# Rescheduling of the last attention batch on the tensor, scalar and vector engines: output projection split into half-bank blocks, PSUM banks reassigned, first expert rows turned earlier

A Trainium2 kernel in raw Bass, reviewed for correctness before it was run.

## The reference

~~~python
import numpy as np
import jax
import jax.numpy as jnp
def _softmax(x, axis=-1):
    return jax.nn.softmax(x, axis=axis)
def _gelu(x):
    return jax.nn.gelu(x, approximate=True)
def _silu(x):
    return jax.nn.silu(x)
def _sigmoid(x):
    return jax.nn.sigmoid(x)
def _layernorm(x, axis=-1, eps=1e-05):
    m = jnp.mean(x, axis=axis, keepdims=True)
    v = jnp.var(x, axis=axis, keepdims=True)
    return (x - m) / jnp.sqrt(v + eps)
def _scatter_add(tgt, idx, src, axis=0):
    return tgt.at[idx].add(src)
def _segment_sum(src, seg, n):
    return jax.ops.segment_sum(src, seg, n)
kernel_name = 'mk_prb_d1_jaxref_r4_48e697'
def setup_inputs(seed: int=0):
    np.random.seed(seed)
    _w = jnp.asarray
    def _L0_attn_setup():
        import jax, jax.numpy as jnp
        import numpy as np
        B, N, D = (4, 1024, 256)
        H, F = (16, 128)
        HD = D // H
        key = jax.random.key(seed)
        k1, k2, k3, k4, k5 = jax.random.split(key, 5)
        x = jax.random.normal(k1, (B, N, D), dtype=jnp.float32)
        W_qkv = jax.random.normal(k2, (3 * D, D), dtype=jnp.float32) * np.sqrt(2.0 / D)
        proj = jax.random.normal(k3, (H, HD, F), dtype=jnp.float32) / np.sqrt(HD)
        W_out = jax.random.normal(k4, (D, D), dtype=jnp.float32) * np.sqrt(2.0 / D)
        b_out = jnp.zeros((D,), dtype=jnp.float32)
        return {'x': x, 'W_qkv': W_qkv, 'proj': proj, 'W_out': W_out, 'b_out': b_out}
    _L0_attn_in = _L0_attn_setup()
    def _L0_ffn_setup():
        import jax, jax.numpy as jnp
        import numpy as np
        from jax import lax
        D = 256
        H = 1024
        E = 8
        TOPK = 2
        key = jax.random.key(seed)
        ks = jax.random.split(key, 7)
        s = 0.02
        return {'x': jax.random.normal(ks[0], (2, 512, D), dtype=jnp.float32), 'W1': jax.random.normal(ks[1], (E, D, H), dtype=jnp.float32) * s, 'b1': jnp.zeros((E, H), dtype=jnp.float32), 'W2': jax.random.normal(ks[2], (E, H, D), dtype=jnp.float32) * s, 'b2': jnp.zeros((E, D), dtype=jnp.float32), 'Wr': jax.random.normal(ks[3], (D, E), dtype=jnp.float32) * s, 'br': jnp.zeros((E,), dtype=jnp.float32)}
    _L0_ffn_in = _L0_ffn_setup()
    _d = {'L0_attn_x': _L0_attn_in['x'], 'L0_attn_W_qkv': _L0_attn_in['W_qkv'], 'L0_attn_proj': _L0_attn_in['proj'], 'L0_attn_W_out': _L0_attn_in['W_out'], 'L0_attn_b_out': _L0_attn_in['b_out'], 'L0_ffn_W1': _L0_ffn_in['W1'], 'L0_ffn_b1': _L0_ffn_in['b1'], 'L0_ffn_W2': _L0_ffn_in['W2'], 'L0_ffn_b2': _L0_ffn_in['b2'], 'L0_ffn_Wr': _L0_ffn_in['Wr'], 'L0_ffn_br': _L0_ffn_in['br']}
    _x0 = _d['L0_attn_x']
    _d['L0_attn_x'] = jax.random.normal(jax.random.fold_in(jax.random.key(seed), 1), (8, 512, 256), dtype=_x0.dtype)
    del _x0
    return _d
def reference(L0_attn_x, L0_attn_W_qkv, L0_attn_proj, L0_attn_W_out, L0_attn_b_out, L0_ffn_W1, L0_ffn_b1, L0_ffn_W2, L0_ffn_b2, L0_ffn_Wr, L0_ffn_br):
    def _L0_attn_ref(x, W_qkv, proj, W_out, b_out):
        import jax, jax.numpy as jnp
        import numpy as np
        B, N, D = (4, 1024, 256)
        H, F = (16, 128)
        HD = D // H
        b, n, d = x.shape
        qkv = x @ W_qkv.T
        q, k, v = jnp.split(qkv, 3, axis=-1)
        reshp = lambda t: t.reshape(b, n, H, HD).transpose(0, 2, 1, 3)
        q, k, v = (reshp(q), reshp(k), reshp(v))
        q_p = jax.nn.elu(jnp.einsum('bhnd,hdf->bhnf', q, proj)) + 1.0
        k_p = jax.nn.elu(jnp.einsum('bhnd,hdf->bhnf', k, proj)) + 1.0
        kv = jnp.einsum('bhnf,bhnd->bhfd', k_p, v)
        attn = jnp.einsum('bhnf,bhfd->bhnd', q_p, kv)
        k_sum = k_p.sum(axis=2)
        z = 1.0 / (jnp.einsum('bhnf,bhf->bhn', q_p, k_sum) + 1e-08)
        attn = attn * z[..., None]
        attn = attn.transpose(0, 2, 1, 3).reshape(b, n, d)
        return attn @ W_out.T + b_out
    def _L0_ffn_ref(x, W1, b1, W2, b2, Wr, br):
        import jax, jax.numpy as jnp
        import numpy as np
        from jax import lax
        D = 256
        H = 1024
        E = 8
        TOPK = 2
        B, S, _ = x.shape
        xf = x.reshape(-1, D)
        logits = xf @ Wr + br
        topv, _ = lax.top_k(logits, TOPK)
        thresh = topv[:, TOPK - 1:TOPK]
        masked = jnp.where(logits >= thresh, logits, -jnp.inf)
        weights = jax.nn.softmax(masked, axis=-1)
        h = jax.nn.gelu(jnp.einsum('td,edh->eth', xf, W1) + b1[:, None, :], approximate=False)
        expert_out = jnp.einsum('eth,ehd->etd', h, W2) + b2[:, None, :]
        out = jnp.einsum('etd,te->td', expert_out, weights)
        return out.reshape(B, S, D)
    x = L0_attn_x
    xn = _layernorm(x, axis=-1)
    x = x + _L0_attn_ref(xn, L0_attn_W_qkv, L0_attn_proj, L0_attn_W_out, L0_attn_b_out) + _L0_ffn_ref(xn, L0_ffn_W1, L0_ffn_b1, L0_ffn_W2, L0_ffn_b2, L0_ffn_Wr, L0_ffn_br)
    return x
_drawn_inputs = setup_inputs
def setup_inputs(seed=0):
    import zlib
    import numpy as np
    out = dict(_drawn_inputs(seed))
    spreads = {'L0_attn_b_out': (0.0, 0.1),
     'L0_ffn_b1': (0.0, 0.319),
     'L0_ffn_b2': (0.0, 0.1),
     'L0_ffn_br': (0.0, 0.1)}
    factors = {'L0_attn_proj': 3.951}
    for name, (base, spread) in spreads.items():
        noise = np.random.default_rng([zlib.crc32(name.encode()), seed]).standard_normal(out[name].shape)
        drawn = base * np.exp(spread * noise) if base else spread * noise
        out[name] = jnp.asarray(drawn.astype(out[name].dtype))
    for name, factor in factors.items():
        out[name] = (out[name] * factor).astype(out[name].dtype)
    return out
~~~

## The kernel before

This version passed the check below.

Parts that the change does not touch are left out, as marked.

~~~python
import concourse.bass as bass
from concourse import mybir
F32 = mybir.dt.float32
F32R = mybir.dt.float32r
BF16 = mybir.dt.bfloat16
I32 = mybir.dt.int32
U32 = mybir.dt.uint32
ACT = mybir.ActivationFunctionType
ALU = mybir.AluOpType
AX_X = mybir.AxisListType.X
P = 128
NB, NTOK, D = 8, 512, 256
TOKENS = NB * NTOK
HEADS, HD, FEAT = 16, 16, 128
KT = D // P
NT = NTOK // P
E, HID = 8, 1024
MT = HID // P
T = 384
SUB = T // P
CAP = TOKENS + T
TT = -(-TOKENS // T)
FAR = 65536.0
THIRD = 21846
ROWW = 272
W_COL, TOK_COL = D, D + E
SKIP = E * CAP
EPS = 1e-5
QKVR = 3 * D + E
PAIRS = HEADS // 2
DOWN = 2.0 ** -16
EXP_BIAS = -1.0 - 16 * 0.6931471805599453
SROWS = 97
WARM = 25
C_ID, C_TRI, C_SLOT, C_TOK, C_PAD, C_EPS = 0, 128, 256, 288, 320, 323
C_T, C_LIM, C_OFF = 324, 336, 344
C_END = C_OFF + E * TT
def constants():
# ... lines 39 to 43 left out
    c[:, C_SLOT:C_SLOT + NT * E] = np.tile(np.arange(E) * CAP - SKIP, NT)
# ... lines 45 to 51 left out
def build(nc, x, w_in, proj, w_out, b_out, experts, b1, b2, br, consts, out):
    xg = nc.dram_tensor("xg", (E * CAP, ROWW), F32, kind="Internal").ap()
# ... lines 54 to 140 left out
    Sq = sb("Sq", [P, PAIRS, 512], F32R)
    win = sb_at("win", [P, KT, QKVR], F32, r_qp)
    wout = sb_at("wout", [P, KT, D], F32, r_qp + 6208)
    praw = sb_at("praw", [P, HEADS, FEAT], F32, r_qp + 8256)
    phi = sb_at("phi", [P, HEADS, FEAT], F32R, r_qp + 16448)
    KB = 1024
    wh = [sb_at("wh0", [P, 4096], F32R, r_kp), sb_at("wh1", [P, 4096], F32R, r_qp)]
    wl = [sb_at("wl0", [P, 4096], F32R, r_kp + 16 * KB), sb_at("wl1", [P, 4096], F32R, r_qp + 16 * KB)]
    wraw = sb_at("wraw", [P, 4096], F32, r_sk)
    gxh = sb_at("gxh", [P, KT, T], F32R, r_xt)
    gxl = sb_at("gxl", [P, KT, T], F32R, r_xt + 3 * KB)
    grow = sb_at("grow", [P, SUB, ROWW], F32, r_xin)
    gblk = sb_at("gblk", [P, T // 32, KT, 32], F32, r_xin)
    gtok = sb_at("gtok", [P, SUB, E + 8], F32, r_xin + 3 * KB)
    gx32 = sb_at("gx32", [P, T // 32, KT, 32], F32, r_xin + 8 * KB)
    h32 = sb_at("h32", [P, MT, T], F32, r_wt)
    hh = sb_at("hh", [P, MT, T], F32R, r_qd)
    hl = sb_at("hl", [P, MT, T], F32R, r_qd + 12 * KB)
    assert r_xt - r_kp >= 32 * KB and r_sk - r_xt >= 7 * KB and r_qd - r_sk >= 16 * KB
    assert r_wo - r_wt >= 12 * KB and SUB * ROWW * 4 <= NT * D * 4 and place[0] - r_qd >= 24 * KB
    place[0] = r_xt + 6 * KB
    b1c = sb("b1c", [P, 2, MT], F32)
    wnext = sb("wnext", [P, SUB, E], F32)
    wcur = sb("wcur", [P, SUB, 1], F32)
    inext = sb("inext", [P, SUB], F32)
    icur = sb("icur", [P, SUB, 1], U32)
    assert place[0] <= r_sk
    ytmp = sb_at("ytmp", [P, SUB, D], F32, r_num)
    ysb = sb_at("ysb", [P, SUB, D], F32, r_num + 3 * KB)
    def bank(name):
        return nc.alloc_psum_tensor(name, [P, 512], F32)
    F = [bank(f"F{i}") for i in range(4)]
    WK = [bank(f"WK{i}") for i in range(2)]
    NUM, DEN = bank("NUM"), bank("DEN")
    T_BANK = [WK[0], NUM]
    QK_BANK = [NUM, WK[0], WK[1], WK[0]]
    V_BANK = [WK[1], NUM, DEN, NUM]
    KV, STATE, POS = DEN, WK[0], DEN
    ATT_BANK = [NUM, WK[0], WK[1], DEN]
    TOK_BANK = [WK[1], DEN, WK[0], NUM]
    AT_BANK = [WK[0], WK[1]]
    PROJ_BANK = [WK[1], NUM]
    ATT_LAST = [DEN, NUM, WK[0], WK[1]]
    TOK_LAST = [WK[1], NUM, WK[0], WK[1]]
    PROJ_LAST = [WK[1], WK[0]]
    COUNT = NUM
    Y_BANK = [NUM, DEN, WK[0]]
    sem = nc.alloc_semaphore
    s_cst = sem("s_cst")
    s_w = sem("s_w")
    s_br = sem("s_br")
    s_b1 = sem("s_b1")
    s_wo = sem("s_wo")
    s_zero = sem("s_zero")
    s_one = sem("s_one")
    s_ones = sem("s_ones")
    s_praw = sem("s_praw")
    s_warm = sem("s_warm")
    s_unit = sem("s_unit")
    s_wTh = sem("s_wTh")
    s_setup = sem("s_setup")
    s_stack = sem("s_stack")
    s_minus = sem("s_minus")
    x_ld = sem("x_ld")
    xres_ld = sem("xres_ld")
    xn_rdy = sem("xn_rdy")
    xn_first = sem("xn_first")
    xT_full = sem("xT_full")
    qk_full = sem("qk_full")
    v_full = sem("v_full")
    pos_full = sem("pos_full")
    pos_read = sem("pos_read")
    state_full = sem("state_full")
    proj_full = sem("proj_full")
    f_full = sem("f_full")
    exp_done = sem("exp_done")
    feat = sem("feat")
    kv_done = sem("kv_done")
    kv_rdy = sem("kv_rdy")
    state_rdy = sem("state_rdy")
    attn_done = sem("attn_done")
    att_rdy = sem("att_rdy")
    tok_full = sem("tok_full")
    rec_rdy = sem("rec_rdy")
    at_rdy = sem("at_rdy")
# ... lines 226 to 246 left out
    xres_rdy = sem("xres_rdy")
    o_rdy = sem("o_rdy")
    row_st = sem("row_st")
    tot_rdy = sem("tot_rdy")
# ... lines 251 to 266 left out
    gxh_rdy = sem("gxh_rdy")
    gxl_rdy = sem("gxl_rdy")
    h_full = sem("h_full")
    gelu = sem("gelu")
# ... lines 271 to 279 left out
    ROUTE_STEPS = 8
    NORM_STEPS, CUBE = 9, 0.375
    STEPS_AT = {19: (0, 1), 21: (2,), 23: (3, 4), 24: (5,), 25: (6,), 26: (7,), 29: (8,)}
    PIECES, PIECE = 4, 1024
    TURN = 2
    FIRST_ROWS_INC = 16 * 7
    ROWS_INC = 16 * 5
    STACK_INC = 16 * 12
    STACK_HALF = 16 * 6
    SENT_INC = 16 * NT * 2
    MORE_INC = 16 * NT * (E - 2)
# ... lines 291 to 304 left out
    def k_unit(u, first):
        if first and u < 8:
            return (u % 4) // 2, 2 * (u % 2) + u // 4
        return u // 4, u % 4
# ... lines 309 to 316 left out
    def _(sp):
# ... lines 318 to 333 left out
        def load_xres(b):
            sp.wait_ge(o_rdy, 2 * b + 2)
            sp.dma_start(xres[:, :, :], x_rows[b]).then_inc(xres_ld, 16)
        def stack_first_k():
# ... lines 338 to 362 left out
        def store_o(b):
            sp.wait_ge(o_rdy, 2 * b + 4)
            sp.dma_start(out_rows[b], o_sb[:, :, :]).then_inc(row_st, 16)
        load_x(1)
# ... lines 367 to 445 left out
    def _(pe):
# ... lines 447 to 485 left out
        def unit(b, u, first=False):
            wait(pe, feat, 32 * b + u - 3)
            if u < 16:
                if first and u == 0:
                    pe.wait_ge(sk_half, STACK_HALF)
                if u == (4 if first else 0):
# ... lines 492 to 499 left out
                    pe.wait_ge(sq_ld, STACK_INC * (b + 1))
                h = u - 16
                last = nc.tensor.matmul(F[h % 4][:, :], stacked_proj[0:SROWS, h, :], Sq[0:SROWS, place_of(h // 2), :],
                                        start=True, stop=True)
            last.then_inc(f_full, 1)
        def kv(b, n):
            for c in range(4):
                for j in range(4):
                    h = 4 * c + j
                    last = nc.tensor.matmul(KV[32 * j:32 * j + 32, c * P:(c + 1) * P], vext[:, n, h, :],
                                            kp[:, n % 2, h * FEAT:(h + 1) * FEAT],
                                            start=n == 0 and c == 0, stop=n == NT - 1, skip_group_check=True)
            last.then_inc(kv_done, 1)
        def state_T(b):
            for c in range(4):
                last = nc.tensor.transpose(STATE[:, c * P:(c + 1) * P], kv_sb[:, c * P:(c + 1) * P], ident)
            last.then_inc(state_full, 1)
        def attend(b, c, banks=ATT_BANK):
            if c == 3:
                pe.wait_ge(feat, 32 * b + 32)
            for j in range(4):
                h = 4 * c + j
                last = nc.tensor.matmul(banks[c][32 * j:32 * j + 32, :], st_w[:, h, :], qp[:, h, :],
                                        start=True, stop=True)
            last.then_inc(attn_done, 1)
        def to_tokens(b, n, banks=TOK_BANK):
            if n == 0:
                pe.wait_ge(att_rdy, 4 * b + 4)
            for c in range(4):
                last = nc.tensor.transpose(banks[n][:, c * P:(c + 1) * P], att_sb[:, c, n * P:(n + 1) * P], ident)
            last.then_inc(tok_full, 1)
        def to_heads(b, g):
            if g == 0:
                pe.wait_ge(at_rdy, 4 * b + 4)
            for n in range(NT):
                last = nc.tensor.matmul(AT_BANK[g][:, n * P:(n + 1) * P], at[:, n, g * P:(g + 1) * P], ident,
                                        start=n == 0, stop=n == NT - 1, is_transpose=True, skip_group_check=True)
            last.then_inc(at_full, 1)
        def heads_rest(b, g):
            pe.wait_ge(ath_rdy, 2 * b + g + 1)
            nc.tensor.matmul(AT_BANK[g][:, :], minus[:, :], ath[:, g, :], start=False, stop=True,
                             skip_group_check=True).then_inc(atr_full, 1)
        def project(b, i, banks=PROJ_BANK):
            if i == 0:
                pe.wait_ge(atl_rdy, 2 * b + 2)
            for n in range(2):
                tok = slice((2 * i + n) * P, (2 * i + n + 1) * P)
                for g in range(2):
                    last = mm3(banks[i][:, n * D:(n + 1) * D], ath[:, g, tok], atl[:, g, tok],
                               WOh[:, g, :], WOl[:, g, :], g == 0, g == 1)
            last.then_inc(proj_full, 1)
        def first_rows_T():
            pe.wait_ge(grow_ld, FIRST_ROWS_INC)
            for k in range(KT):
                for s in range(SUB):
                    last = nc.tensor.transpose(WK[k][:, s * P:(s + 1) * P],
                                               grow[:, s, k * P:(k + 1) * P], ident)
            last.then_inc(gx_full, 1)
        def iteration(b, first=False):
            for u in range(32):
                if not (first and u < 4):
                    unit(b, u, first)
                if first and u == 7:
                    prefix(0)
                if u == 0 and not first:
                    wait(pe, o_rdy, 2 * b - 1)
                    attend(b - 1, 2)
                if u == 1 and not first:
                    pe.wait_ge(pos_read, b + 1)
                    attend(b - 1, 3)
                if u == 2 and not first:
                    pe.wait_ge(att_rdy, 4 * b - 2)
                    tokens_T(b + 1, 0)
                    pe.wait_ge(o_rdy, 2 * b)
                    tokens_T(b + 1, 1)
                if u == 5 and not first:
                    to_tokens(b - 1, 0)
                    to_tokens(b - 1, 1)
                    pe.wait_ge(xtl_rdy, 2 * b + 3)
                    to_tokens(b - 1, 2)
                if u == 5:
                    qk_group(b + 1, 0)
                if u == 9:
                    if not first:
                        pe.wait_ge(at_rdy, 4 * b - 3)
                    v_logits(b + 1, 0)
                if u == 10:
                    if first:
                        pe.wait_ge(pos_read, 1)
                    else:
                        pe.wait_ge(at_rdy, 4 * b - 2)
                    kv(b, 0)
                if u == 11:
                    kv(b, 1)
                    qk_rest(b + 1, 0)
                if u == 13:
# ... lines 596 to 602 left out
                if u == 17:
                    kv(b, 2)
                if u == 18:
                    qk_rest(b + 1, 1)
                if u == 19:
                    kv(b, 3)
                if u == 20:
                    if not first:
# ... lines 611 to 628 left out
                if u == 27:
# ... lines 630 to 635 left out
                    qk_group(b + 1, 3)
                if u == 28 and not first:
                    heads_rest(b - 1, 1)
                if u == 29:
                    pe.wait_ge(v_rdy, NT * b + 8)
                    attend(b, 0)
                if u == 30:
                    qk_rest(b + 1, 3)
                    if not first:
                        project(b - 1, 0)
                    prefix(b + 1)
                if u == 31:
                    if not first:
                        pe.wait_ge(att_rdy, 4 * b + 1)
                        project(b - 1, 1)
                    pe.wait_ge(qkl_rdy, 4 * b + 8)
                    attend(b, 1)
        def keep_clock(bank):
            nc.tensor.matmul(bank[:, :], ones[:, :], ones[:, :].unsqueeze(1).to_broadcast([P, NT, P]),
                             start=True, stop=True)
        def final_iteration(b):
            for u in range(32):
                unit(b, u)
                if u == 2:
                    pe.wait_ge(o_rdy, 2 * b - 1)
                    attend(b - 1, 2)
                if u == 3:
                    pe.wait_ge(o_rdy, 2 * b)
                    pe.wait_ge(tot_rdy, 1)
                    nc.tensor.matmul(COUNT[:, 0:E], ones[:, :], totb[:, :],
                                     start=True, stop=True).then_inc(pos_full, 1)
                    pe.wait_ge(pos_read, b + 1)
                    attend(b - 1, 3)
                if u == 6:
                    to_tokens(b - 1, 0, TOK_LAST)
                    pe.wait_ge(pos_read, b + 2)
                    to_tokens(b - 1, 1, TOK_LAST)
                    to_tokens(b - 1, 2, TOK_LAST)
                if u == 7:
                    kv(b, 0)
                if u == 8:
                    pe.wait_ge(at_rdy, 4 * b - 3)
                    to_tokens(b - 1, 3, TOK_LAST)
                if u == 11:
                    kv(b, 1)
                    to_heads(b - 1, 0)
                    to_heads(b - 1, 1)
                if u == 14:
                    heads_rest(b - 1, 0)
                    heads_rest(b - 1, 1)
                if u == 15:
                    kv(b, 2)
                if u == 16:
                    project(b - 1, 0)
                if u in (17, 18, 25, 26):
                    keep_clock(WK[0])
                if u == 19:
                    kv(b, 3)
                if u == 20:
                    project(b - 1, 1)
                if u == 21:
                    pe.wait_ge(kv_rdy, b + 1)
                    state_T(b)
                if u == 24:
                    pe.wait_ge(state_rdy, b + 1)
                    attend(b, 0, ATT_LAST)
                if u == 27:
                    pe.wait_ge(o_rdy, 2 * b + 2)
                    first_rows_T()
                if u == 28:
                    attend(b, 1, ATT_LAST)
                if u == 29:
                    pe.wait_ge(att_rdy, 4 * b + 1)
                if u >= 29:
                    keep_clock(DEN)
                if u == 31:
                    pe.wait_ge(gxl_rdy, 1)
                    attend(b, 2, ATT_LAST)
        def first_tokens_T():
            for n in range(NT):
                if n < NT - 1:
                    pe.wait_ge(xn_first, n + 1)
                else:
                    pe.wait_ge(xn_rdy, 1)
                for k in range(KT):
                    last = nc.tensor.transpose(F[k][:, n * P:(n + 1) * P], xn[:, n, k * P:(k + 1) * P], ident)
                    if n == NT - 1:
                        last.then_inc(xT_full, 1)
        def first_k_groups():
            def term(i, k, w, t, first=False, last=False):
                return nc.tensor.matmul(QK_BANK[i][:, :], w[:, k, D + i * P:D + i * P + P], t[:, k, :],
                                        start=first, stop=last)
            pe.wait_ge(xth_rdy, 1)
            for i in range(2):
                term(i, 0, WTh, xTh, first=True)
            pe.wait_ge(s_setup, 1)
            for i in range(2):
                term(i, 0, WTl, xTh)
            pe.wait_ge(xth_rdy, 2)
            for i in range(2):
                term(i, 1, WTh, xTh)
                term(i, 1, WTl, xTh)
            pe.wait_ge(xtl_rdy, 1)
            for i in range(2):
                term(i, 0, WTh, xTl)
            pe.wait_ge(xtl_rdy, 2)
            for i in range(2):
                term(i, 1, WTh, xTl, last=True).then_inc(qk_full, 1)
        pe.wait_ge(s_warm, 1)
        for _ in range(WARM):
            nc.tensor.matmul(DEN[:, :], ones[:, :], ones[:, :].unsqueeze(1).to_broadcast([P, NT, P]),
                             start=True, stop=True)
        pe.wait_ge(s_cst, 16)
        first_tokens_T()
        first_k_groups()
        pe.wait_ge(s_minus, 1)
        qk_rest(0, 0)
        pe.wait_ge(s_setup, 3)
        v_logits(0, 0)
# ... lines 755 to 769 left out
        pe.wait_ge(v_rdy, NT)
        tokens_T(1, 0, DEN)
        tokens_T(1, 1)
        for u in range(2, 4):
# ... lines 774 to 784 left out
            for k in range(KT):
                last = mm3(F[m % 4][:, 0:n * P], w1[0][:, k, hid], w1[1][:, k, hid],
                           gxh[:, k, 0:n * P], gxl[:, k, 0:n * P], k == 0, k == KT - 1)
            last.then_inc(h_full, 1)
        def ffn2(g, w, s, chunks=range(MT), outputs=1):
            w2 = [t[w][:, 2048:4096].rearrange("p (m d) -> p m d", m=MT) for t in (wh, wl)]
            pe.wait_ge(y_rdy, SUB * g + s + 1)
            row = slice(s * P, (s + 1) * P)
            for m in chunks:
                if s == 0 and m % 2 == 0:
                    pe.wait_ge(hl_rdy, 4 + 4 * g + m // 2 + 1)
                last = mm3(Y_BANK[s][:, 0:D], hh[:, m, row], hl[:, m, row],
                           w2[0][:, m, :], w2[1][:, m, :], m == 0, m == MT - 1)
            if chunks[-1] == MT - 1:
                last.then_inc(y_full, outputs)
        def numbers(name):
            return [pe.alloc_register(f"{name}_{i}") for i in ("first", "full", "end")]
        NUMS = [numbers("even"), numbers("odd")]
        def load_numbers(e, w):
            _, (first, full, end) = nc.values_load_multi_w_load_instructions(
                tile_nums[0:1, bass.ds(e, 1), :], engines=(pe.engine,))
            for r, v in zip(NUMS[w], (first & 127, full & 127, end & 127)):
                pe.reg_mov(r, v)
        def tile(g, e, w, n=SUB):
            pe.wait_ge(w_rdy, e + 1)
            pe.wait_ge(gxl_rdy, g + 1)
            for m in range(MT):
                ffn1(g, w, m, n)
                if m == 3:
                    load_numbers(e + 1, 1 - w)
            late = (range(MT - 4, MT),) if n == SUB else (range(MT - 4, MT - 2), range(MT - 2, MT))
            for chunks in (range(MT - 4), *late):
                for s in range(2):
                    ffn2(g, w, s, chunks, outputs=SUB - n + 1 if s == n - 1 else 1)
            if n == SUB:
                ffn2(g, w, SUB - 1)
        def ffn1_last(m):
            if m < 4:
                pe.wait_ge(feat, 32 * NB - 3 + m)
            ffn1(0, 0, m)
        pe.sem_inc(y_full, SUB)
        pe.wait_ge(w1_rdy, 1)
        ffn1_last(0)
        attend(NB - 1, 3, ATT_LAST)
        for m in range(1, 4):
            ffn1_last(m)
        for n in range(NT):
            to_tokens(NB - 1, n)
        for m in range(4, 7):
            ffn1_last(m)
        for g in range(2):
            to_heads(NB - 1, g)
        ffn1_last(7)
        for g in range(2):
            heads_rest(NB - 1, g)
        pe.wait_ge(w_rdy, 1)
        ffn2(0, 0, 0, range(MT - 2))
        for i in range(2):
            project(NB - 1, i, PROJ_LAST)
        ffn2(0, 0, 0, range(MT - 2, MT))
        load_numbers(0, 0)
        ffn2(0, 0, 1)
        load_numbers(1, 1)
        pe.wait_ge(o_rdy, 2 * NB + 2)
        ffn2(0, 0, 2)
        def tiles(e, w, skip=0):
            first, full, end = [pe.snap(r) for r in NUMS[w]]
            with pe.If(first + skip < full):
                with pe.Fori(first + skip, full) as g:
                    tile(g, e, w)
            with pe.If(full < end):
                with pe.Fori(full, end) as g:
                    tile(g, e, w, n=SUB - 1)
        tiles(0, 0, skip=1)
        with pe.Fori(0, E // 2 - 1) as i:
            tiles(2 * i + 1, 1)
            tiles(2 * i + 2, 0)
        tiles(E - 1, 1)
    @block.scalar
    def _(act):
        A = nc.scalar.activation
        def weights_qkv_hi():
            act.wait_ge(s_w, 16)
            A(WTh[:, :, :], win[:, :, :], ACT.Copy).then_inc(s_wTh, 1)
        def projections_hi():
# ... lines 870 to 903 left out
        def at_lo(b, g):
            act.wait_ge(atr_full, 2 * b + g + 1)
            A(atl[:, g, :], AT_BANK[g][:, :], ACT.Copy).then_inc(atl_rdy, 1)
        def copy_att(b, c, banks=ATT_BANK):
            act.wait_ge(attn_done, 4 * b + c + 1)
            A(att_sb[:, c, :], banks[c][:, :], ACT.Identity, bias=cst[:, C_EPS:C_EPS + 1]).then_inc(att_rdy, 1)
        def copy_kv(b):
            act.wait_ge(kv_done, NT * b + NT)
# ... lines 912 to 917 left out
        def first_rows_hi():
            act.wait_ge(gx_full, 1)
            for k in range(KT):
                A(gxh[:, k, :], WK[k][:, 0:T], ACT.Copy).then_inc(gxh_rdy, 1)
        def rows_hi(g):
            act.wait_ge(gx_turned, g)
            for k in range(KT):
                A(gxh[:, k, :].rearrange("p (j b) -> p j b", b=32), gx32[:, :, k, :], ACT.Copy).then_inc(gxh_rdy, 1)
        def iteration(b, first=False):
            for u in range(32):
                if not (first and u < 4):
                    exp(b, u)
                if first and u == 6:
                    route(0)
                if u == 0 and not first:
                    copy_att(b - 1, 1)
                    copy_att(b - 1, 2)
# ... lines 935 to 943 left out
                    qk_lo(b + 1, 0)
                if u == 15:
                    qk_hi(b + 1, 1)
                if u == 19:
                    qk_lo(b + 1, 1)
                    v_copy(b + 1, 0)
                if u == 20:
                    copy_kv(b)
                    if not first:
                        at_hi(b - 1, 0)
                    qk_hi(b + 1, 2)
                    if not first:
                        at_lo(b - 1, 0)
                if u == 22:
                    qk_lo(b + 1, 2)
                if u == 23:
                    v_copy(b + 1, 1)
                if u == 25:
                    state(b)
                if u == 26:
                    v_copy(b + 1, 2)
                    v_copy(b + 1, 3)
                    if not first:
                        at_hi(b - 1, 1)
                if u == 27:
                    qk_hi(b + 1, 3)
                if u == 28:
                    route(b + 1)
                    if not first:
                        at_lo(b - 1, 1)
                if u == 29:
                    qk_lo(b + 1, 3)
                    copy_att(b, 0)
        def final_iteration(b):
            for u in range(32):
                exp(b, u)
                if u == 0:
                    copy_att(b - 1, 1)
                if u == 2:
                    copy_att(b - 1, 2)
                if u == 3:
                    copy_att(b - 1, 3)
                if u == 12:
                    at_hi(b - 1, 0)
                    at_hi(b - 1, 1)
                if u == 15:
                    at_lo(b - 1, 0)
                    at_lo(b - 1, 1)
                if u == 20:
                    copy_kv(b)
                if u == 22:
                    state(b)
                if u == 25:
                    copy_att(b, 0, ATT_LAST)
                if u == 28:
                    first_rows_hi()
                    copy_att(b, 1, ATT_LAST)
        def weights_hi(e, w, c):
            if c == 0:
                act.wait_ge(raw_ld, 32 * e + 16)
            cols = slice(c * PIECE, (c + 1) * PIECE)
            A(wh[w][:, cols], wraw[:, cols], ACT.Copy).then_inc(wh_rdy, 1)
        weights_qkv_hi()
        act.wait_ge(s_cst, 16)
        A(minus[:, :], ident, ACT.Copy, scale=-1.0).then_inc(s_minus, 1)
        for k in range(KT):
            tokens_hi(0, k, F[k])
        projections_hi()
        qk_hi(0, 0)
        qk_hi(0, 1)
        qk_lo(0, 0)
        qk_lo(0, 1)
        weights_out_hi()
        act.wait_ge(s_zero, 1)
        v_copy(0, 0)
        for n in range(1, NT):
            v_copy(0, n)
        qk_hi(0, 2)
        exp(0, 0)
        exp(0, 1)
        qk_lo(0, 2)
        qk_hi(0, 3)
        tokens_hi(1, 0, DEN)
        tokens_hi(1, 1)
        exp(0, 2)
        exp(0, 3)
        qk_lo(0, 3)
        iteration(0, first=True)
        with act.Fori(1, NB - 1) as b:
            iteration(b)
        final_iteration(NB - 1)
        def hidden(g, w, q):
            act.wait_ge(hl_rdy, 4 * g + q + 1)
            for m in (2 * q, 2 * q + 1):
                act.wait_ge(h_full, MT * g + m + 1)
                A(h32[:, m, :], F[m % 4][:, 0:T], ACT.Gelu, bias=b1c[:, w, m:m + 1]).then_inc(gelu, 1)
            if q == 0:
                act.wait_ge(y_full, SUB * g + SUB)
            act.wait_ge(gelu, 4 + MT * g + 2 * q + 2)
# ... lines 1043 to 1051 left out
        act.sem_inc(gelu, 4)
        copy_att(NB - 1, 2, ATT_LAST)
        copy_att(NB - 1, 3, ATT_LAST)
        act.wait_ge(b1_rdy, 1)
        hidden(0, 0, 0)
# ... lines 1057 to 1066 left out
        end_0 = act.value_load(counts_i[0:1, 1, 1:2], min_val=1, max_val=E * TT)
        act.wait_ge(o_rdy, 2 * NB + 2)
        act.dma_start(out_rows[NB - 1], o_sb[:, :, :]).then_inc(row_st, 16)
        load_raw = load_raw_on(act)
# ... lines 1071 to 1102 left out
    def _(dve):
        V = nc.vector
# ... lines 1105 to 1169 left out
        def norm_rows(b, lo, hi, in_blocks=False):
# ... lines 1171 to 1173 left out
            for n in range(lo, hi):
                last = V.tensor_scalar(xn[:, n, :], xin[:, n, :], mv[:, n, 0:1], rs[:, 1, n:n + 1],
                                       ALU.subtract, ALU.mult)
                if in_blocks and n < NT - 1:
                    last.then_inc(xn_first, 1)
            if hi == NT:
# ... lines 1180 to 1227 left out
        def features(b, u, first=False):
# ... lines 1229 to 1235 left out
            else:
                h = u - 16
                dst = qp[:, h, :]
                if h % 4 == 0:
                    wait(dve, attn_done, 4 * (b - 1) + h // 4 + 1)
            V.scalar_tensor_tensor(dst, F[u % 4][:, :], DOWN, e_ring[:, u % 4, :], ALU.max, ALU.min).then_inc(feat, 1)
        def reciprocals(b, n, banks=TOK_BANK):
            dve.wait_ge(tok_full, NT * b + n + 1)
            heads = banks[n][:, :].rearrange("p (h c) -> p h c", c=32)
            V.reciprocal(rec[:, n, :], heads[:, :, HD]).then_inc(rec_rdy, 1)
        def products(b, n, banks=TOK_BANK):
            dve.wait_ge(rec_rdy, NT * b + n + 1)
            heads = banks[n][:, :].rearrange("p (h c) -> p h c", c=32)
            V.tensor_tensor(at[:, n, :].rearrange("p (h d) -> p h d", d=HD), heads[:, :, 0:HD],
                            rec[:, n, :].unsqueeze(2).to_broadcast([P, HEADS, HD]), ALU.mult).then_inc(at_rdy, 1)
        def residual(b, i, banks=PROJ_BANK):
            if i == 0:
                dve.wait_ge(xres_rdy, b + 1)
                wait(dve, row_st, 16 * b)
            dve.wait_ge(proj_full, 2 * b + i + 1)
            V.tensor_tensor(o_sb[:, 2 * i:2 * i + 2, :], banks[i][:, :].rearrange("p (n d) -> p n d", d=D),
                            xres[:, 2 * i:2 * i + 2, :], ALU.add).then_inc(o_rdy, 1)
        def first_rows_lo():
            for k in range(KT):
                dve.wait_ge(gxh_rdy, k + 1)
                last = V.tensor_tensor(gxl[:, k, :], WK[k][:, 0:T], f32(gxh[:, k, :]), ALU.subtract)
            last.then_inc(gxl_rdy, 1)
        def first_rows_tokens():
            V.tensor_copy(wnext[:, :, :], grow[:, :, W_COL:W_COL + E])
# ... lines 1265 to 1269 left out
        def rows_lo(g):
            for k in range(KT):
                dve.wait_ge(gxh_rdy, KT * g + k + 1)
                last = V.tensor_tensor(gxl[:, k, :].rearrange("p (j b) -> p j b", b=32), gx32[:, :, k, :],
                                       f32(gxh[:, k, :]).rearrange("p (j b) -> p j b", b=32), ALU.subtract)
            last.then_inc(gxl_rdy, 1)
        def rows_tokens(g):
            V.tensor_copy(wnext[:, :, :], gtok[:, :, 0:E])
            V.tensor_copy(inext[:, :], gtok[:, :, TOK_COL - W_COL]).then_inc(grow_free, 1)
        def iteration(b, first=False, ahead=True):
            for u in range(32):
                if u == 0 and not first:
                    norm_rows(b + 1, 0, 4)
                if first and u == 5:
                    route_top(0)
                    route_mask(0)
                if first and u == 6:
                    route_count(0)
                if first and u == 7:
                    route_weights(0)
                if first and u == 8:
                    numbers_of(0)
                if first and u == 9:
                    dve.wait_ge(s_zero, 2)
                    slots_of(0)
                if u == 2:
                    tokens_lo(b + 1, 0, DEN if first else None)
                    tokens_lo(b + 1, 1)
                if u == 16 and not first:
                    reciprocals(b - 1, 3)
                    products(b - 1, 3)
                if ahead:
# ... lines 1302 to 1308 left out
                    for i in STEPS_AT.get(u, ()):
                        norm_step(b + 2, i)
                if u == 14 and first:
                    weights_out_lo()
                if u == 27:
# ... lines 1314 to 1325 left out
                    if u == 7:
                        products(b - 1, 1)
                    if u == 9:
                        reciprocals(b - 1, 2)
                    if u == 10:
                        products(b - 1, 2)
                    if u == 30:
                        residual(b - 1, 0)
                    if u == 31:
                        residual(b - 1, 1)
                if u == 31:
                    slots_of(b + 1)
                features(b, u, first)
        def final_iteration(b):
            dve.sem_inc(hl_rdy, 4)
            dve.sem_inc(y_rdy, SUB)
            for u in range(32):
                if u == 0:
                    V.tensor_tensor(totb[:, :], cumb[:, :], msum[:, :], ALU.add).then_inc(tot_rdy, 1)
                    dve.sem_inc(grow_free, 1)
                if u == 4:
                    row_counts()
                if u == 6:
                    reciprocals(b - 1, 0, TOK_LAST)
                    reciprocals(b - 1, 1, TOK_LAST)
                    products(b - 1, 0, TOK_LAST)
                if u == 7:
                    products(b - 1, 1, TOK_LAST)
                    reciprocals(b - 1, 2, TOK_LAST)
                if u == 8:
                    products(b - 1, 2, TOK_LAST)
                if u == 9:
                    reciprocals(b - 1, 3, TOK_LAST)
                if u == 10:
                    products(b - 1, 3, TOK_LAST)
                if u == 17:
                    dve.wait_ge(s_b1, 16)
                    V.tensor_copy(b1c[:, 0, :], b1T[:, 0:MT]).then_inc(b1_rdy, 1)
                if u == 21:
                    residual(b - 1, 0)
                if u == 24:
                    residual(b - 1, 1)
                if u == 30:
                    first_rows_lo()
                features(b, u)
        def tile_counts():
            blocks_1()
            blocks_2()
            blocks_3()
            blocks_4()
            blocks_5()
            for e in range(1, E + 1):
                first_tiles_of(e)
            short_blocks()
            tile_table()
        def weights_lo(e, w, c):
            cols = slice(c * PIECE, (c + 1) * PIECE)
            if c == 1:
                V.tensor_copy(b1c[:, w, :], b1T[:, bass.ds(e * MT, MT)])
            dve.wait_ge(wh_rdy, PIECES * e + c + 1)
            last = V.tensor_tensor(wl[w][:, cols], wraw[:, cols], f32(wh[w][:, cols]), ALU.subtract)
            if c == PIECES - 1:
                last.then_inc(w_rdy, 1)
        cnt, tiles_, first_ = counts[:, 0, 0:E], counts[:, 1, 0:E], counts[:, 2, :]
        full_, blocks_, limit_ = counts[:, 3, 0:E], counts[:, 4, 0:E], counts[:, 5, 0:E]
        def row_counts():
            dve.wait_ge(pos_full, NB + 1)
            V.tensor_copy(cnt, COUNT[:, 0:E]).then_inc(pos_read, 1)
            dve.wait_ge(pos_read, NB + 1)
            V.tensor_copy(counts_i[:, 0, 0:E], cnt).then_inc(cnt_rdy, 1)
            link(V.tensor_scalar(counts_i[:, 1, 0:E], cnt, float(P - 1), None, ALU.add))
        def blocks_1():
            join()
            link(V.tensor_scalar(counts_i[:, 2, 0:E], counts_i[:, 1, 0:E], P.bit_length() - 1, None, ALU.logical_shift_right))
        def blocks_2():
            join()
            link(V.tensor_scalar(blocks_, counts_i[:, 2, 0:E], 2.0, None, ALU.max))
        def blocks_3():
            join()
            V.scalar_tensor_tensor(limit_, blocks_, float(P), cst[:, C_LIM:C_LIM + E], ALU.mult, ALU.add)
            link(V.tensor_scalar(counts_i[:, 1, 0:E], blocks_, 2.0, float(THIRD), ALU.add, ALU.mult))
        def blocks_4():
            join()
            link(V.tensor_scalar(counts_i[:, 2, 0:E], counts_i[:, 1, 0:E], 16, None, ALU.logical_shift_right))
            V.tensor_tensor(first_row[:, :].rearrange("p (e t) -> p e t", e=E), cst[:, C_OFF:C_OFF + E * TT].rearrange("p (e t) -> p e t", e=E),
# ... lines 1411 to 1425 left out
        def tile_table():
# ... lines 1427 to 1431 left out
            V.tensor_copy(counts_i[:, 1, 0:E + 1], first_[:, 0:E + 1]).then_inc(route_rdy, 1)
        dve.sem_inc(o_rdy, 2)
        norm_stats(0, 0, NT)
        join()
# ... lines 1436 to 1656 left out
PREFIX = ("L0_attn_", "L0_ffn_")
def kernel(**inputs):
# ... lines 1659 to 1664 left out
    args = [nc.dram_tensor(n, a.shape, _mybir.dt.from_np(a.dtype), kind="ExternalInput").ap() for n, a in arrays.items()]
    out = nc.dram_tensor("out", (TOKENS + T, D), F32, kind="ExternalOutput").ap()
# ... lines 1667 to 1670 left out
~~~

## The change

The final attention batch has no following batch to overlap with, so its filler work is spread more evenly between the feature units. The projection of the previous batch is issued one 128-token block at a time, two key-value products move a step earlier behind explicit `feat` waits, and two attends move a step earlier. The third attend goes to `DEN`, which frees `WK[0]` for the first expert rows. Those rows are then transposed and split sooner, so the expert phase can start with its operands ready.

~~~diff
--- before.py
+++ after.py
@@ -179,9 +179,9 @@
     ATT_BANK = [NUM, WK[0], WK[1], DEN]
     TOK_BANK = [WK[1], DEN, WK[0], NUM]
     AT_BANK = [WK[0], WK[1]]
     PROJ_BANK = [WK[1], NUM]
-    ATT_LAST = [DEN, NUM, WK[0], WK[1]]
+    ATT_LAST = [DEN, NUM, DEN, WK[1]]
     TOK_LAST = [WK[1], NUM, WK[0], WK[1]]
     PROJ_LAST = [WK[1], WK[0]]
     COUNT = NUM
     Y_BANK = [NUM, DEN, WK[0]]
@@ -538,17 +538,18 @@
         def heads_rest(b, g):
             pe.wait_ge(ath_rdy, 2 * b + g + 1)
             nc.tensor.matmul(AT_BANK[g][:, :], minus[:, :], ath[:, g, :], start=False, stop=True,
                              skip_group_check=True).then_inc(atr_full, 1)
-        def project(b, i, banks=PROJ_BANK):
-            if i == 0:
+        def project(b, i, banks=PROJ_BANK, blocks=range(2)):
+            if i == 0 and blocks[0] == 0:
                 pe.wait_ge(atl_rdy, 2 * b + 2)
-            for n in range(2):
+            for n in blocks:
                 tok = slice((2 * i + n) * P, (2 * i + n + 1) * P)
                 for g in range(2):
                     last = mm3(banks[i][:, n * D:(n + 1) * D], ath[:, g, tok], atl[:, g, tok],
                                WOh[:, g, :], WOl[:, g, :], g == 0, g == 1)
-            last.then_inc(proj_full, 1)
+            if blocks[-1] == 1:
+                last.then_inc(proj_full, 1)
         def first_rows_T():
             pe.wait_ge(grow_ld, FIRST_ROWS_INC)
             for k in range(KT):
                 for s in range(SUB):
@@ -675,42 +676,46 @@
                     kv(b, 0)
                 if u == 8:
                     pe.wait_ge(at_rdy, 4 * b - 3)
                     to_tokens(b - 1, 3, TOK_LAST)
-                if u == 11:
+                if u == 10:
+                    pe.wait_ge(feat, 32 * b + 8)
                     kv(b, 1)
+                if u == 12:
                     to_heads(b - 1, 0)
                     to_heads(b - 1, 1)
-                if u == 14:
+                if u == 15:
+                    kv(b, 2)
                     heads_rest(b - 1, 0)
                     heads_rest(b - 1, 1)
-                if u == 15:
-                    kv(b, 2)
-                if u == 16:
-                    project(b - 1, 0)
-                if u in (17, 18, 25, 26):
+                if u in (16, 25, 26):
                     keep_clock(WK[0])
-                if u == 19:
+                if u == 17:
+                    project(b - 1, 0, blocks=(0,))
+                if u == 18:
+                    project(b - 1, 0, blocks=(1,))
+                    pe.wait_ge(feat, 32 * b + 16)
                     kv(b, 3)
                 if u == 20:
-                    project(b - 1, 1)
+                    project(b - 1, 1, blocks=(0,))
                 if u == 21:
                     pe.wait_ge(kv_rdy, b + 1)
                     state_T(b)
-                if u == 24:
+                    project(b - 1, 1, blocks=(1,))
+                if u == 23:
                     pe.wait_ge(state_rdy, b + 1)
                     attend(b, 0, ATT_LAST)
+                if u == 26:
+                    pe.wait_ge(o_rdy, 2 * b + 1)
+                    first_rows_T()
                 if u == 27:
                     pe.wait_ge(o_rdy, 2 * b + 2)
-                    first_rows_T()
-                if u == 28:
                     attend(b, 1, ATT_LAST)
                 if u == 29:
                     pe.wait_ge(att_rdy, 4 * b + 1)
                 if u >= 29:
                     keep_clock(DEN)
                 if u == 31:
-                    pe.wait_ge(gxl_rdy, 1)
                     attend(b, 2, ATT_LAST)
         def first_tokens_T():
             for n in range(NT):
                 if n < NT - 1:
@@ -823,8 +828,9 @@
                 pe.wait_ge(feat, 32 * NB - 3 + m)
             ffn1(0, 0, m)
         pe.sem_inc(y_full, SUB)
         pe.wait_ge(w1_rdy, 1)
+        pe.wait_ge(gxl_rdy, 1)
         ffn1_last(0)
         attend(NB - 1, 3, ATT_LAST)
         for m in range(1, 4):
             ffn1_last(m)
@@ -982,22 +988,23 @@
                 if u == 2:
                     copy_att(b - 1, 2)
                 if u == 3:
                     copy_att(b - 1, 3)
-                if u == 12:
+                if u == 13:
                     at_hi(b - 1, 0)
                     at_hi(b - 1, 1)
-                if u == 15:
+                if u == 16:
                     at_lo(b - 1, 0)
                     at_lo(b - 1, 1)
-                if u == 20:
+                if u == 19:
                     copy_kv(b)
                 if u == 22:
                     state(b)
-                if u == 25:
+                if u == 24:
                     copy_att(b, 0, ATT_LAST)
-                if u == 28:
+                if u == 27:
                     first_rows_hi()
+                if u == 29:
                     copy_att(b, 1, ATT_LAST)
         def weights_hi(e, w, c):
             if c == 0:
                 act.wait_ge(raw_ld, 32 * e + 16)
@@ -1364,9 +1371,9 @@
                 if u == 21:
                     residual(b - 1, 0)
                 if u == 24:
                     residual(b - 1, 1)
-                if u == 30:
+                if u == 29:
                     first_rows_lo()
                 features(b, u)
         def tile_counts():
             blocks_1()
~~~

## The check

The check is the build for the chip, then a run in the instruction-level simulator with its race detector on. The run must end, and the outputs must be finite and agree with the reference within bounds. The ways it can end:

A. it passes
B. a data race: two accesses to the same memory (SBUF, PSUM or DRAM) that nothing orders, a PSUM bank conflict among them
C. a semaphore race: a wait that different increments can meet, or an increment or clear that is not ordered with a wait and can change what the wait sees
D. deadlock or hang: instructions wait on each other for ever, whether the build finds the cycle, the simulator stops, or the run times out
E. NaN or inf turns up in an output or on the way
F. wrong values: finite, but they differ from the reference by more than the check allows
G. a read of memory that was never written or still holds another tile's data, or an access out of bounds
H. the build refuses the kernel: no space, an operand or instruction that the hardware rules do not allow, or a check of the builder such as low-precision accumulation
I. the chip stops the program with an error

## The review, before the run

The change touches only the final batch (b = 7) and the entry to the expert phase. `project` keeps its default `blocks=range(2)` for the other batches, where it behaves as before.

**`WK[0]` around u = 12 to 17 (least trust).**
- At u = 12 `to_heads(b - 1, 0)` fills `AT_BANK[0]`, which is `WK[0]`.
- At u = 15 `heads_rest(b - 1, 0)` adds the negated high part, leaving the low part in `WK[0]` for ScalarE.
- ScalarE reads it in `at_lo(b - 1, 0)`, now at u = 16: `A(atl[:, g, :], AT_BANK[g][:, :], ACT.Copy).then_inc(atl_rdy, 1)`.
- ScalarE runs `exp(b, u)` first at each u, so this read follows exp 16, which needs the PE's unit 16.
- At u = 16 the PE issues unit 16 and then `keep_clock(WK[0])`, from `if u in (16, 25, 26)`. That is a `start=True` matmul over all 512 columns.
- The only wait for the reader is `pe.wait_ge(atl_rdy, 2 * b + 2)` inside `project`, now first called at u = 17, after the keep-clock matmul.
- The waits in unit 16 (`feat` at 32b+13, `sq_ld`) cannot cover `at_lo`, because `at_lo` comes after unit 16 in dependency order.

Before the change, `project(b - 1, 0)` at u = 16 waited for `atl_rdy`, and the clock-keeping matmuls came at 17 and 18, so they were ordered. Now a PE write and a ScalarE read of the same bank have nothing between them. The matmul is likely to land first, because ScalarE still has exp 16 to run. `atl` would then hold 128s from the ones product. The Trainium skill's PSUM page says a TensorE write and a ScalarE read on the same bank and quadrant collide unless a semaphore separates them.

**Other places checked:**
- `kv(b, 1)` at u = 10 waits for `feat` 32b+8, so features 4 to 7 are present. `kv(b, 2)` is covered by unit 15's wait of 32b+12. `kv(b, 3)` waits for 32b+16. None closes a cycle: DVE's token work before those features depends only on PE steps at u ≤ 8.
- `to_heads` at u = 12 waits for `at_rdy` 4b, so all DVE readers of the token banks are done. `at_hi` at ScalarE u = 13 follows it, and `heads_rest` waits for `ath_rdy`.
- `proj_full` still rises once per i, under `if blocks[-1] == 1`. The second block's start clears written bits, not the finished first block's data.
- `copy_kv` at 19 follows `kv(b, 3)` at 18. The PE waits for `kv_rdy` before `state_T`, and for `state_rdy` before the attend at 23. That attend needs `feat` 32b+20, which unit 23 gives.
- Keep-clock at u = 25 and 26 writes `WK[0]` after `state_rdy`, so the state has been read.
- `first_rows_T` at 26 waits for `o_rdy` 2b+1 = 15: the initial 2, then 12 from batches 0 to 5, then the first residual of batch 6. That residual frees `WK[1]`. `attend(b, 1)` waits for 16, which frees `NUM`.
- `DEN` is used again by keep-clock and `attend(b, 2)` after `att_rdy` 4b+1, so `copy_att(b, 0)` has finished. Unit 31's wait of 32b+28 covers heads 8 to 11.
- `gxl_rdy` is now awaited before `ffn1_last(0)`, hence before `attend(NB - 1, 3)` writes `WK[1]`.
- `first_rows_hi` at 27 and `first_rows_lo` at 29 are ordered by `gx_full` and `gxh_rdy`.
- Shapes, dtypes, memory placement and semaphore totals do not change.

The wrong values are a consequence of the same unordered pair, and the race detector should report that pair first.

Chances: A 4%, B 86%, C 2%, D 2%, E 1%, F 4%, G 0.5%, H 0.5%, I 0%.

Forecast: B

## The result

The version failed with a data race.

~~~text
PsumBankConflict: PSUM bank conflict (core 0): Activation READ(WK0) and the earlier PE WRITE(WK0) both use PSUM bank 4, partitions 0-31, and nothing orders them: the earlier instruction is PE instruction #1886 and engine Activation is only synchronized with PE instructions through #1885. Two engines may not access one 2048-byte PSUM bank within the same 32-partition quadrant at the same time, reads included and whether or not their bytes overlap (here partitions 0-127 on PE and 0-127 on Activation): the bank is one single-ported RAM per partition and the hardware does not arbitrate. On trn2 the NEFF runs to completion and NRT reports TRAINIUM_NC_ERROR_TYPE_PSUM_COLLISION (NRT_EXEC_COMPLETED_WITH_ERR, code 1004), a colliding read can return corrupted data and a colliding Activation or DVE write is mostly dropped; measured for every pairing of a PE write, an Activation read or write and a DVE read or write in one block, clean across quadrants and across banks. Order the two with a semaphore wait, or put them on different banks. (neuron-cc's scheduler fences such pairs, in a pass concourse does not run; Tile serializes the accesses to each PSUM bank.)
Prior Instruction I-2247 :  PE Matmult out=[dt.float32@WK0_set:[[512, 128], [1, 512]]] in=[dt.bfloat16@ones_51_set:[[128, 128], [0, 4], [1, 128]], dt.bfloat16@ones_51_set:[[128, 128], [1, 128]]] start_tensor_calc=True stop_tensor_calc=True tile_size=(128, 128) tile_position=(0, 0) 
Current Instruction I-4634 : ACT Activation wait:S[atr_full]>=13 out=[dt.float32r@atl_99_set:[[1024, 128], [1, 512]]] in=[dt.float32@WK0_set:[[512, 128], [1, 512]], 0, 1, 0] func=ActivationFunctionType.Copy  update:S[atl_rdy]++1
~~~

## The repair

A later version passed the same check. Against the failing version:

~~~diff
--- before.py
+++ after.py
@@ -681,19 +681,21 @@
                     pe.wait_ge(feat, 32 * b + 8)
                     kv(b, 1)
                 if u == 12:
                     to_heads(b - 1, 0)
                     to_heads(b - 1, 1)
                 if u == 15:
                     kv(b, 2)
                     heads_rest(b - 1, 0)
                     heads_rest(b - 1, 1)
-                if u in (16, 25, 26):
+                if u == 16:
+                    keep_clock(NUM)
+                if u in (24, 25):
                     keep_clock(WK[0])
                 if u == 17:
                     project(b - 1, 0, blocks=(0,))
                 if u == 18:
                     project(b - 1, 0, blocks=(1,))
                     pe.wait_ge(feat, 32 * b + 16)
                     kv(b, 3)
                 if u == 20:
                     project(b - 1, 1, blocks=(0,))
~~~

## Why

The fault is one clock-keeping matmul in the last batch (b = 7): `if u in (16, 25, 26):` followed by `keep_clock(WK[0])`.

**What `WK[0]` holds at that moment.** At u = 12 `to_heads(b - 1, 0)` fills `AT_BANK[0]`, which is `WK[0]`. At u = 15 `heads_rest(b - 1, 0)` adds the negated high part there and raises `atr_full`. The remainder is live until ScalarE copies it out in `at_lo(b - 1, 0)`, which the change moved from u = 15 to u = 16.

**Which instructions the tool names.** ScalarE waits for `2 * b + g + 1` with batch 6 and g = 0. That is 13, matching `wait:S[atr_full]>=13`. The PE write takes both operands from `ones` and covers all 512 columns of `WK0`. It is the keep-clock matmul at u = 16. The ones at 25 and 26 cannot be it, since the PE has waited for both `atl_rdy` increments by then.

**Why nothing orders them.**
- On the PE, unit 16 is followed directly by the keep-clock matmul. `keep_clock` has no wait of its own.
- Unit 16 waits for `feat` at 32·7 + 16 − 3 = 237, which covers features 0 to 12. `at_lo` runs after exp 16 on ScalarE, so neither that wait nor `sq_ld` can cover it.
- The only PE wait for this reader is `pe.wait_ge(atl_rdy, 2 * b + 2)` in `project`, here 14. It is now first reached at u = 17, one step too late.
- From the other side, ScalarE knows the PE only through what it has waited for. The tool says through #1885, with the matmul at #1886. That fits exp 16 waiting for unit 16's `f_full`. The body of `exp` is left out, so this link is inferred.

Before the change, `project(b - 1, 0)` stood at u = 16 and took the `atl_rdy` wait. The keep-clock matmuls at 17 and 18 followed it in PE order and were safe.

**The repair.** `if u == 16:` with `keep_clock(NUM)` removes the fault. `NUM` is idle between u = 12 and u = 20. Its last reader is `products(b - 1, 1, TOK_LAST)` on DVE, and `to_heads` waits for `at_rdy` 28, the last of that batch's products. The next user is `project(b - 1, 1, blocks=(0,))` at u = 20, on the PE itself, which starts its block afresh. The overwrite of `WK[0]` is gone, so this is a cure, not a silenced check.

Changing `(25, 26)` to `(24, 25)` has nothing to do with the conflict. At 25 and 26 the matmuls already followed the `state_rdy` wait at u = 23, and `first_rows_T` at 26 comes later in the same PE stream. At 24 they are still behind that wait.

**Not settled.** No run shows the u = 16 line alone passing. Moving that keep-clock matmul after the first `project` block at u = 17 should also order it (not run). The output values of the failing version are not shown, because the check stopped at the conflict.

## On a chip

A failure is to be expected there too, though no chip run is shown. The Trainium skill's PSUM page says the hardware does not arbitrate a TensorE write against a ScalarE read of one bank and quadrant at the same time: it raises `PSUM_COLLISION`, the run ends with status 1004, and the reader can get wrong data. Even without a same-cycle overlap, the code has a `start=True` matmul overwriting the remainder that `atl` needs, so a write that lands first gives wrong projections.

## The review in hindsight

The review was right in both letter and place. The deciding step was to ask, for the moved filler matmul, which wait protects the bank's pending reader. It found that wait inside another function: "The only wait for the reader is `pe.wait_ge(atl_rdy, 2 * b + 2)` inside `project`, now first called at u = 17, after the keep-clock matmul."

It also closed the escape routes by checking that unit 16's `feat` and `sq_ld` waits cannot cover `at_lo`. It compared this with the old order, in which `project` at u = 16 stood ahead of the keep-clock matmuls. The tool's pair, including the PE write as the earlier access, is the one it described.

Its remark that `atl` would hold 128s rests on the fill of `ones`, which is left out, and no run shows it.

## What to carry to other kernels

A matmul issued only to keep the clock up is a full write to a PSUM bank, and needs the same ordering against that bank's readers as any other write. When a step is delayed or split, list the waits it contained and look for later instructions on that engine that relied on them without a wait of their own. For each filler write, name the bank's last pending reader and the wait on the writing engine that proves it done, or choose a bank whose readers an earlier wait already covers. Check as well that the bank holds no open accumulation group and no result still to be read, and that its next user on another engine is ordered after the filler.
